# A change to a kernel

A Trainium2 kernel in raw Bass. Each change is traced through the code before it is run; then its result is given, and at the end why.

## The inputs

From the reference program:

~~~python
kernel_name = 'mk_seq_preln_d2_jaxref_r4_0a4b6d'
~~~

The reference program's inputs, by name, type and shape:

~~~text
L0_attn_x: float32 [16, 512, 256]
L0_attn_w_qkv: float32 [256, 3072]
L0_attn_w_out: float32 [1024, 256]
L0_attn_ln_g: float32 [256]
L0_attn_ln_b: float32 [256]
L0_attn_mem_beta: float32 [1, 16, 1, 1]
L0_ffn_gate_w: float32 [8, 256]
L0_ffn_correction_bias: float32 [8]
L0_ffn_Wg: float32 [8, 256, 128]
L0_ffn_Wu: float32 [8, 256, 128]
L0_ffn_Wd: float32 [8, 128, 256]
L0_ffn_Wg_s: float32 [256, 128]
L0_ffn_Wu_s: float32 [256, 128]
L0_ffn_Wd_s: float32 [128, 256]
L1_attn_ln1_g: float32 [256]
L1_attn_ln1_b: float32 [256]
L1_attn_WQ: float32 [256, 256]
L1_attn_bQ: float32 [256]
L1_attn_WK: float32 [256, 256]
L1_attn_bK: float32 [256]
L1_attn_WV: float32 [256, 256]
L1_attn_bV: float32 [256]
L1_attn_WO: float32 [256, 256]
L1_attn_bO: float32 [256]
L1_attn_Wg: float32 [256, 256]
L1_attn_bg: float32 [256]
L1_attn_A: float32 [64]
L1_attn_Bw: float32 [256, 64]
L1_attn_Cw: float32 [64, 256]
L1_attn_ln2_g: float32 [256]
L1_attn_ln2_b: float32 [256]
L1_attn_W1: float32 [256, 1024]
L1_attn_b1: float32 [1024]
L1_attn_W2: float32 [1024, 256]
L1_attn_b2: float32 [256]
L1_ffn_gate_w: float32 [8, 256]
L1_ffn_w_gate: float32 [8, 128, 256]
L1_ffn_w_up: float32 [8, 128, 256]
L1_ffn_w_down: float32 [8, 256, 128]
~~~

## The kernel

This version passes the check below. Parts that the changes do not touch are left out, as marked.

~~~python
import itertools
from contextlib import ExitStack
import concourse.bass as bass
from concourse import mybir
F32 = mybir.dt.float32
F32R = mybir.dt.float32r
BF16 = mybir.dt.bfloat16
I32 = mybir.dt.int32
ALU = mybir.AluOpType
ACT = mybir.ActivationFunctionType
AX = mybir.AxisListType
P = 128
D = 256
DC = D // P
SEQ = 512
T = SEQ // P
NSEQ = 16
EPS = 1e-5
class Order:
    def __init__(self, eng, sem):
        self.eng, self.sem, self.n, self.base, self.per = eng, sem, 0, 0, 0
    def link(self, ins):
        ins.then_inc(self.sem, 1)
        self.n += 1
        self.eng.wait_ge(self.sem, self.base + self.n)
    def step(self, it):
        if isinstance(it, int) and it == 0:
            self.start = self.n
        elif not self.per:
            self.per = self.n
        if self.per:
            self.base = self.start + it * self.per
        else:
            self.base = self.start
        self.n = 0
# ... lines 36 to 51 left out
def moe_phase(nc, name, src, dst, wg_d, wu_d, wd_d, gate_d, bias_d, lower_d, half_d, ident_d, shared):
    E = wg_d.shape[1]
    E0 = 1 if shared else 0
    NE = E - E0
# ... lines 56 to 61 left out
    with ExitStack() as ctx:
        def sb(nm, shape, dt=F32):
            return ctx.enter_context(nc.sbuf_tensor(f"{name}_{nm}", shape, dt))
        def ps(nm, shape):
            return ctx.enter_context(nc.psum_tensor(f"{name}_{nm}", shape, F32))
        def sem(nm):
            return ctx.enter_context(nc.semaphore(f"{name}_{nm}"))
# ... lines 69 to 77 left out
        half = sb("half", [P, T])
        eps = sb("eps", [P, T])
        ident = sb("ident", [P, P])
        x_in = sb("x_in", [P, 2, T, D])
# ... lines 82 to 86 left out
        stats = sb("stats", [P, T, 6])
        mv = sb("mv", [P, T, 2])
        var = sb("var", [P, T])
        rstd = sb("rstd", [P, T])
        carrier = sb("carrier", [P, 1])
# ... lines 92 to 104 left out
        cw = sb("cw", [P, 2, T, NE])
# ... lines 106 to 109 left out
        loaded = sem("loaded")
        split = sem("split")
        x_loaded = sem("x_loaded")
        var_ready = sem("var_ready")
        rstd_ready = sem("rstd_ready")
# ... lines 115 to 131 left out
        dve_order = sem("dve_order")
        pool_order = sem("pool_order")
# ... lines 134 to 136 left out
        block = ctx.enter_context(nc.Block())
        @block.sync
        def _(sp):
            sp.dma_start(x_in[:, 0], src_v[0]).then_inc(x_loaded, 16)
            sp.dma_start(wgu_raw[:, 0, :], wg_d.rearrange("p e c i -> p (e c i)")).then_inc(loaded, 16)
            sp.dma_start(wgu_raw[:, 1, :], wu_d.rearrange("p e c i -> p (e c i)")).then_inc(loaded, 16)
            sp.dma_start(wd_raw[:], wd_d.rearrange("p e d -> p (e d)")).then_inc(loaded, 16)
            sp.dma_start(gate[:], gate_d).then_inc(loaded, 16)
            sp.dma_start(lower[:], lower_d).then_inc(loaded, 16)
            sp.dma_start(half[:], half_d).then_inc(loaded, 16)
            sp.dma_start(ident[:], ident_d).then_inc(loaded, 16)
            if shared:
                sp.dma_start(bias[:], bias_d).then_inc(loaded, 16)
            def body(it, par):
                if not last_step(it):
                    sp.wait_ge(var_ready, it + 1)
                    if not first_step(it):
                        sp.wait_ge(acc_done, (it - 1) * T * E + T)
                    sp.dma_start(x_in[:, 1 - par], sequence(src_v, it + 1)).then_inc(x_loaded, 16)
                sp.wait_ge(acc_done, (it + 1) * T * E)
                sp.dma_start(sequence(dst_v, it), acc[:]).then_inc(stored, 16)
            steps(sp, body)
            sp.wait_ge(stored, 16 * NSEQ)
        @block.gpsimd
        def _(pool):
            order = Order(pool, pool_order)
            pool.wait_ge(loaded, 16 * LOADS)
            order.link(nc.gpsimd.memset(eps[:], EPS))
            def body(it, par):
                order.step(it)
                pool.wait_ge(var_ready, it + 1)
                order.link(nc.gpsimd.tensor_tensor(var[:], mv[:, :, 1], eps[:], ALU.add))
                nc.gpsimd.tensor_tensor(rstd[:], var[:], half[:], ALU.pow).then_inc(rstd_ready, 1)
            steps(pool, body)
        @block.scalar
        def _(act):
# ... lines 173 to 232 left out
        def _(dve):
            order = Order(dve, dve_order)
            link = order.link
            nc.vector.memset(carrier[:], 0.0)
            def stats_of(it, par):
                dve.wait_ge(x_loaded, (it + 1) * 16)
# ... lines 239 to 244 left out
                last.then_inc(var_ready, 1)
            def normalise(it, par):
                dve.wait_ge(rstd_ready, it + 1)
# ... lines 248 to 252 left out
            def ranks(a, n):
                for t in range(T):
                    me = a[:, t, 0:n].unsqueeze(2).to_broadcast([P, n, n])
                    other = a[:, t, 0:n].unsqueeze(1).to_broadcast([P, n, n])
# ... lines 257 to 276 left out
            def weights_top4(it, par):
# ... lines 278 to 281 left out
                nc.vector.scalar_tensor_tensor(cw[:, par], cw[:, par], 2.5, total[:].unsqueeze(2).to_broadcast([P, T, NE]), ALU.mult, ALU.mult).then_inc(routed, 1)
# ... lines 283 to 294 left out
            def lo_sub(it, par):
                dve.wait_ge(hi_ready, it + 1)
                nc.vector.tensor_tensor(xT_lo[:, par], xT[:], xT_hi[:, par].bitcast(F32), ALU.subtract).then_inc(lo_ready, 1)
# ... lines 298 to 304 left out
            def h_lo_sub(it, par, e):
# ... lines 306 to 309 left out
                nc.vector.tensor_tensor(h_lo[:, k, :], h_sb[:, k, :], h_hi[:, k, :].bitcast(F32), ALU.subtract).then_inc(hlo_ready, 1)
            def accumulate(it, par, e):
                for t in range(T):
# ... lines 313 to 321 left out
                    else:
                        nc.vector.scalar_tensor_tensor(acc[:, t, :], y_ps[:, t, :], cw[:, par, t, e - E0:e - E0 + 1], into, ALU.mult, ALU.add).then_inc(acc_done, 1)
# ... lines 324 to 327 left out
            nc.vector.tensor_tensor(wd_lo[:].rearrange("p e d -> p (e d)"), wd_raw[:], wd_hi[:].bitcast(F32).rearrange("p e d -> p (e d)"), ALU.subtract).then_inc(split, 1)
# ... lines 329 to 373 left out
        def _(pe):
# ... lines 375 to 413 left out
            pe.wait_ge(loaded, 16 * LOADS)
# ... lines 415 to 438 left out
SEG = 32
SEGS = SEQ // SEG
PAIRS = HEADS // 2
# ... lines 442 to 453 left out
    def __init__(self, sem, count, at=lambda i: True, step=1):
        self.sem, self.step, self.seen = sem, step, {}
# ... lines 456 to 463 left out
def attn0_phase(nc, x, out, wqk_d, wv_d, wo_d, lng_d, lnb_d, beta_heads_d, cos_d, sin_d, window_d, half_d, ident_d):
    NB = NSEQ // BSEQ
    N = NB * GROUPS * SEGS
    NR = NB * QUADS
    FIRST = -12
    sems = []
    with ExitStack() as ctx:
        def sb(nm, shape, dt=F32, c=ctx):
            return c.enter_context(nc.sbuf_tensor(f"a_{nm}", shape, dt))
        def ps(nm, shape):
            return ctx.enter_context(nc.psum_tensor(f"a_{nm}", shape, F32))
        def sem(nm):
            sems.append(nc.alloc_semaphore(f"a_{nm}"))
            return sems[-1]
# ... lines 478 to 480 left out
        wqk = [sb(f"wqk_{h}", [P, 2, PAIRS, DC, P], F32R) for h in ("hi", "lo")]
        wv = [sb(f"wv_{h}", [P, DC, HEADS * DH], F32R) for h in ("hi", "lo")]
        wo = [sb(f"wo_{h}", [P, PAIRS, D], F32R) for h in ("hi", "lo")]
        loaded = sem("loaded")
        hi_split = sem("hi_split")
        lo_split = sem("lo_split")
        with ExitStack() as c1:
# ... lines 488 to 490 left out
            block = c1.enter_context(nc.Block())
# ... lines 492 to 494 left out
            def _(sp):
                sp.dma_start(wqk_raw[:], wqk_d).then_inc(loaded, 16)
                sp.dma_start(wv_raw[:], wv_d).then_inc(loaded, 16)
                sp.dma_start(wo_raw[:], wo_d).then_inc(loaded, 16)
            @block.scalar
            def _(act):
                act.wait_ge(loaded, 48)
                for hi, lo, raw in flat:
                    nc.scalar.copy(hi, raw).then_inc(hi_split, 1)
            @block.vector
            def _(dve):
                dve.wait_ge(loaded, 48)
                for n, (hi, lo, raw) in enumerate(flat):
                    dve.wait_ge(hi_split, n + 1)
                    nc.vector.tensor_tensor(lo, raw, hi.bitcast(F32), ALU.subtract).then_inc(lo_split, 1)
# ... lines 510 to 515 left out
        window = sb("window", [P, SEG])
        maskb = sb("maskb", [P, T, SEG], BF16)
        identb = sb("identb", [P, P], BF16)
        ident = sb("ident", [P, P])
        half = sb("half", [P, T])
        eps = sb("eps", [P, T])
        carrier = sb("carrier", [P, 1])
# ... lines 523 to 526 left out
        stats = sb("stats", [P, T, DC, 6])
        mv = sb("mv", [P, T, 2])
        lnt = sb("lnt", [P, 4, T])
        rstd = sb("rstd", [P, T])
        shift = sb("shift", [P, T])
        xT_hl = [sb(f"xT_{h}", [P, QUADS, DC, SEQ], F32R) for h in ("hi", "lo")]
        acc = sb("acc", [P, QUADS, T, D])
        raw = sb("raw", [P, 3, 2, SEQ])
# ... lines 535 to 551 left out
        o_hl = [sb(f"o_{h}", [P, PU, P], F32R) for h in ("hi", "lo")]
# ... lines 553 to 577 left out
        const_in = sem("const_in")
# ... lines 579 to 581 left out
        var_ready = Signal(sem("var_ready"), NR)
        rstd_ready = Signal(sem("rstd_ready"), NR)
# ... lines 584 to 626 left out
        dve_order = sem("dve_order")
        pool_order = sem("pool_order")
        CONSTS = 8
# ... lines 630 to 634 left out
        block = ctx.enter_context(nc.Block())
        @block.sync
        def _(sp):
            for dst, src in ((lng, lng_d), (lnb, lnb_d), (beta, beta_heads_d), (cos, cos_d), (sin, sin_d), (window, window_d), (half, half_d), (ident, ident_d)):
                sp.dma_start(dst[:], src).then_inc(const_in, 16)
# ... lines 640 to 653 left out
            def swaps(m):
                if not 0 <= m < N:
                    return
                for a, (raw_ready, rope_ready, swapped) in enumerate(((rawq_ready, qrope_ready, qswapped), (rawk_ready, krope_ready, kswapped))):
                    raw_ready.wait(sp, m)
                    rope_ready.wait(sp, m - 1)
                    for h in range(2):
                        for e in range(2):
                            to, fr = 64 * h + 32 * e, 64 * h + 32 * (1 - e)
                            sp.dma_start(swap[to:to + 32, a], raw[fr:fr + 32, m % 3, a]).then_inc(swapped.sem, 16)
# ... lines 664 to 674 left out
        def _(pool):
            order = Order(pool, pool_order)
            link = order.link
            pool.wait_ge(const_in, 16 * CONSTS)
            link(nc.gpsimd.memset(eps[:], EPS))
            def inverse_deviations(r):
                var_ready.wait(pool, r)
                link(nc.gpsimd.tensor_tensor(lnt[:, 0], mv[:, :, 1], eps[:], ALU.add))
                link(nc.gpsimd.tensor_tensor(lnt[:, 1], lnt[:, 0], half[:], ALU.pow))
                link(nc.gpsimd.tensor_tensor(lnt[:, 2], lnt[:, 1], lnt[:, 1], ALU.mult))
                link(nc.gpsimd.tensor_tensor(lnt[:, 0], lnt[:, 2], mv[:, :, 1], ALU.mult))
                link(nc.gpsimd.tensor_tensor(lnt[:, 2], lnt[:, 0], eps[:], ALU.add))
                link(nc.gpsimd.tensor_tensor(lnt[:, 3], lnt[:, 2], half[:], ALU.pow))
                nc.gpsimd.tensor_scalar(lnt[:, 0], mv[:, :, 0], -1.0, None, ALU.mult)
                link(nc.gpsimd.tensor_tensor(rstd[:], lnt[:, 1], lnt[:, 3], ALU.mult))
                rstd_ready.by(nc.gpsimd.tensor_tensor(shift[:], lnt[:, 0], rstd[:], ALU.mult))
            def rotate(m):
                if not 0 <= m < N:
                    return
                segments = lambda ap: ap.rearrange("p (w i) -> p w i", i=SEG)
                table = lambda a: a[:].unsqueeze(1).to_broadcast([P, SEQ // SEG, SEG])
                q, k = (segments(raw[:, m % 3, a]) for a in range(2))
                q_sw, k_sw = (segments(swap[:, a]) for a in range(2))
                qswapped.wait(pool, m)
                nc.gpsimd.tensor_tensor(q_sw, q_sw, table(sin), ALU.mult)
                s_ready.wait(pool, m)
                link(nc.gpsimd.tensor_tensor(q, q, table(cos), ALU.mult))
                qrope_ready.by(nc.gpsimd.tensor_tensor(q, q, q_sw, ALU.add))
                kswapped.wait(pool, m)
                nc.gpsimd.tensor_tensor(k_sw, k_sw, table(sin), ALU.mult)
                link(nc.gpsimd.tensor_tensor(k, k, table(cos), ALU.mult))
                krope_ready.by(nc.gpsimd.tensor_tensor(k, k, k_sw, ALU.add))
            for n in STEPS:
                rotate(n + 4)
                if n - 2 in bases:
                    inverse_deviations(bases[n - 2])
        @block.scalar
        def _(act):
            act.wait_ge(const_in, 16 * CONSTS)
# ... lines 714 to 752 left out
            def normalise(r):
                rstd_ready.wait(act, r)
# ... lines 755 to 776 left out
        def _(dve):
            order = Order(dve, dve_order)
# ... lines 779 to 784 left out
            dve.wait_ge(const_in, 16 * CONSTS)
            nc.vector.tensor_copy(identb[:], ident[:])
            nc.vector.tensor_copy(maskb[:], window[:].unsqueeze(1).to_broadcast([P, T, SEG])).then_inc(setup, 1)
            dve.wait_ge(setup, 2)
            link(nc.vector.tensor_scalar(keep[:], beta[:], -1.0, 1.0, ALU.mult, ALU.add))
            def norm(r):
                xln_in.wait(dve, r)
                for t in range(T):
                    for c in range(DC):
                        ins = nc.vector.bn_stats(stats[:, t, c], x_ln[:, c, t])
                link(ins)
                nc.vector.memset(carrier[:], 0.0)
                for t in range(T):
                    ins = nc.vector.bn_aggr(mv[:, t], stats[:, t].rearrange("p c s -> p (c s)"))
                var_ready.by(ins)
# ... lines 800 to 861 left out
            def softmax_sum(n):
                if 0 <= n < N:
# ... lines 864 to 867 left out
                    nc.vector.tensor_tensor(ssum[:], ssum[:], keep[:, g * HU:(g + 1) * HU], ALU.mult).then_inc(dve_order, 1)
                    order.n += 1
            def softmax_end(n):
                if 0 <= n < N:
                    dve.wait_ge(dve_order, order.n)
# ... lines 873 to 910 left out
        def _(pe):
            pe.wait_ge(const_in, 16 * CONSTS)
            pe.wait_ge(setup, 2)
            pe.wait_ge(lo_split, 3)
# ... lines 915 to 1059 left out
            def project_out(n):
# ... lines 1061 to 1068 left out
                for j in range(PU):
                    ins = three(nc, bank_a[:, 0:D], [h[:, j] for h in o_hl], [w[:, g * PU + j] for w in wo], j == 0, j == PU - 1)
# ... lines 1071 to 1092 left out
KB = 2 * P
STATE = 64
DFF = 4 * D
MF = DFF // P
LAG_T, LAG_P = 3, 5
ROWS = 32
OC = H1 * ROWS // P
def attn1_phase(nc, x, out, wqk_d, wvg_d, bw_d, cw_d, wo_d, w1_d, w2_d, spread_d, cols_d, rows_d, b1_d, a_d, window_d, half_d, ident_d):
    x_v = x.rearrange("(n t p) d -> n p t d", t=T, p=P)
    out_v = out.rearrange("(n t p) d -> n p t d", t=T, p=P)
    with ExitStack() as ctx:
        def sb(nm, shape, dt=F32, c=ctx):
            return c.enter_context(nc.sbuf_tensor(f"c_{nm}", shape, dt))
        def ps(nm, shape):
            return ctx.enter_context(nc.psum_tensor(f"c_{nm}", shape, F32))
        def sem(nm):
            return ctx.enter_context(nc.semaphore(f"c_{nm}"))
        def halves(nm, shape):
            return [sb(f"{nm}_{h}", shape, F32R) for h in ("hi", "lo")]
        wqk = halves("wqk", [P, DC, 2 * D])
        wvg = halves("wvg", [P, DC, 2 * D])
        bw = halves("bw", [P, DC, P])
        cw = halves("cw", [P, D])
        wo = halves("wo", [P, OC, D])
# ... lines 1117 to 1148 stand in the diff
        a = sb("a", [P, 1])
# ... lines 1150 to 1167 stand in the diff
        q4 = sb("q4", [P, PAIRS1, SEQ], F32R)
        k4 = sb("k4", [P, PAIRS1, 2, SEQ], F32R)
        v = sb("v", [P, T, H1, ROWS])
        gate = sb("gate", [P, T, D])
        state = sb("state", [P, SEQ])
        state_hl = sb("state_hl", [P, SEQ], F32R)
        nmax = sb("nmax", [P, 4, 2])
        prob = sb("prob", [P, 4, 2, KB])
# ... lines 1176 to 1191 left out
        ff = sb("ff", [P, 2, SEQ])
        hn = ff[:].rearrange("p a (b d) -> p (a b) d", d=D)
        ff_hl = hT_hl
        s_ps = ps("s_ps", [P, 2, 2, KB])
# ... lines 1196 to 1199 left out
        oT = [bank.rearrange("p (g q) -> p g q", q=P) for bank in (o_ps[:], ab_ps[:, 0]) * 2]
        y_ps = s_ps[:].rearrange("p s h k -> p (s h) k")
        s_bank = [s_ps[:, k].rearrange("p h k -> p (h k)") for k in range(2)]
        in_ps = [ab_ps[:, 1], ab_ps[:, 0], s_bank[0], s_bank[1]]
        in_order = ((0, 1), (0, 0), (1, 1), (1, 0))
# ... lines 1205 to 1215 stand in the diff
        hhi_ready = sem("hhi_ready")
        hlo_ready = sem("hlo_ready")
        q_in_psum = sem("q_in_psum")
        zeroed = sem("zeroed")
        qhi_ready = sem("qhi_ready")
# ... lines 1221 to 1255 left out
        h2lo_ready = sem("h2lo_ready")
        ff_in_psum = sem("ff_in_psum")
        ff_ready = sem("ff_ready")
        ffhi_ready = sem("ffhi_ready")
        fflo_ready = sem("fflo_ready")
# ... lines 1261 to 1269 stand in the diff
                body(it)
        def keys_of(i):
            return slice(0 if i else P, KB)
        def head_of(j, h):
            return 2 * j + h
        def place(it, j):
            return (it * PAIRS1 + j) % STAGES, (it * PAIRS1 + j) // STAGES
        def blocks_of(i):
# ... lines 1278 to 1286 stand in the diff
                sp.dma_start(x_in[:], sequence(x_v, it)).then_inc(x_loaded, 16)
            def move_keys(it, j):
                r, use = place(it, j)
                sp.wait_ge(k4_ready, it * PAIRS1 + j + 1)
                for h in range(2):
                    rows_ = slice(h * P // 2, (h + 1) * P // 2)
                    sp.dma_start(k4[rows_, j, h].bitcast(F32), stage[r][rows_].bitcast(F32)).then_inc(k4_moved[r], 16)
            for j in range(HELD):
                move_keys(0, j)
            def body(it):
                for j in range(HELD, PAIRS1):
                    move_keys(it, j)
                if not last_step(it):
                    load(it + 1)
                    for j in range(HELD):
                        move_keys(it + 1, j)
                sp.wait_ge(result_ready, (it + 1) * T)
                sp.dma_start(sequence(out_v, it), res[:]).then_inc(stored, 16)
            bodies(sp, body)
            sp.wait_ge(stored, 16 * NSEQ)
        @block.gpsimd
        def _(pool):
# ... lines 1309 to 1315 stand in the diff
                order.link(nc.gpsimd.tensor_tensor(lnt[:, 1], lnt[:, 0], half[:], ALU.pow))
                order.link(nc.gpsimd.tensor_tensor(lnt[:, 2], lnt[:, 1], lnt[:, 1], ALU.mult))
                order.link(nc.gpsimd.tensor_tensor(lnt[:, 0], lnt[:, 2], mv[:, :, 1], ALU.mult))
                order.link(nc.gpsimd.tensor_tensor(lnt[:, 2], lnt[:, 0], eps[:], ALU.add))
                order.link(nc.gpsimd.tensor_tensor(lnt[:, 3], lnt[:, 2], half[:], ALU.pow))
                nc.gpsimd.tensor_tensor(lnt[:, 4], lnt[:, 1], lnt[:, 3], ALU.mult).then_inc(rstd_ready, 1)
            def inverse_deviation2(it):
                pool.wait_ge(var2_ready, it + 1)
                order.link(nc.gpsimd.tensor_tensor(lnt2[:, 0], mv2[:, :, 1], eps[:], ALU.add))
                nc.gpsimd.tensor_tensor(lnt2[:, 1], lnt2[:, 0], half[:], ALU.pow).then_inc(rstd2_ready, 1)
            def residuals(it):
                after(pool, h2T_in_psum, it * DC)
                for t in range(T):
                    last = nc.gpsimd.tensor_tensor(xb[:, t], x_in[:, t], rows[:, 2], ALU.add)
                for t in range(T):
                    last = nc.gpsimd.tensor_scalar(y[:, t], x_in[:, t], mv[:, t, 0:1], lnt[:, 1, t:t + 1], ALU.subtract, ALU.mult)
                last.then_inc(xb_ready, 1)
            def normalise(it, n):
# ... lines 1334 to 1336 left out
                nc.gpsimd.tensor_tensor(p, p, inv[:, n % 4].unsqueeze(2).to_broadcast([P, 2, KB])[:, :, keys_of(i)], ALU.mult).then_inc(norm_ready, 1)
            def mix_difference(it, t):
                pool.wait_ge(mix_copied, it * T + t + 1)
                link(nc.gpsimd.tensor_tensor(t1[:], mixed[:, 1], mixed[:, 0], ALU.subtract))
# ... lines 1341 to 1349 left out
                    after(pool, h2T_in_psum, it * DC)
                nc.gpsimd.tensor_tensor(x1[:, t], t1[:], y[:, t], ALU.add).then_inc(x1_done, 1)
            def mix_residual(it, t):
                pool.wait_ge(x1_done, it * T + t + 1)
                if t == 0:
# ... lines 1355 to 1361 stand in the diff
                for n in range(NS):
                    normalise(it, n)
                    if n in range(18, 23) or n in range(26, 31):
                        mix[(n - 18) % 8](it, (n - 18) // 8)
                    if n == 16 and not last_step(it):
                        inverse_deviations(it + 1)
# ... lines 1368 to 1374 left out
        @block.scalar
        def _(act):
            act.wait_ge(const_in, 16 * CONSTS)
            act.wait_ge(const_ready, 1)
            def h_hi(it, c):
                act.wait_ge(hT_ready, it * DC + c + 1)
                after(act, in_in_psum, it)
                nc.scalar.copy(hT_hl[0][:, c], hT[:, c]).then_inc(hhi_ready, 1)
            def qk_hi(it, a, m):
                act.wait_ge(q_in_psum, (it * 2 + a) * DC + 2 - m)
                after(act, k4_in_psum, it * PAIRS1)
                nc.scalar.activation(qk_hl[a][0][:, m], in_ps[in_order.index((a, m))], ACT.Identity, bias=(bq, bk)[a][:, m:m + 1]).then_inc(qhi_ready, 1)
            def q4_copy(it, j):
                act.wait_ge(q4_in_psum, it * PAIRS1 + j + 1)
                after(act, s_ready, it * NS)
                nc.scalar.copy(q4[:, j], q4_ps[j]).then_inc(q4_ready, 1)
# ... lines 1391 to 1393 left out
            def state_hi(it):
                act.wait_ge(state_ready, it + 1)
                after(act, mix_in_psum, it * T)
                nc.scalar.copy(state_hl[:], state[:]).then_inc(statehi_ready, 1)
# ... lines 1398 to 1406 left out
            def pT_copy(it, n):
# ... lines 1408 to 1412 left out
                nc.scalar.copy(pT[:, n % 2, :, b[0]:2], t_ps[:, n % 2, :, b[0]:2]).then_inc(pT_ready, 1)
            def mix_copy(it, t):
                act.wait_ge(mix_in_psum, it * T + t + 1)
                after(act, x1_done, it * T + t)
                nc.scalar.copy(mixed[:], c_ps[:]).then_inc(mix_copied, 1)
            def ao_hi(it, t):
# ... lines 1419 to 1424 left out
                nc.scalar.copy(aoT_hl[0][:], oT[t]).then_inc(aohi_ready, 1)
            def h2_hi(it, c):
                act.wait_ge(h2T_ready, it * DC + c + 1)
                after(act, ff_in_psum, it * MF)
                nc.scalar.copy(h2T_hl[0][:, c], h2T[:, c]).then_inc(h2hi_ready, 1)
            def gelu(it, m):
# ... lines 1431 to 1434 left out
                nc.scalar.activation(ff[:, m % 2], ab_ps[:, m % 2], ACT.Gelu, bias=b1[:, m:m + 1]).then_inc(ff_ready, 1)
            def ff_hi(it, m):
                act.wait_ge(ff_ready, it * MF + m + 1)
                after(act, y_in_psum, it * MF + m - 1)
                nc.scalar.copy(ff_hl[0][:, m % 2], ff[:, m % 2]).then_inc(ffhi_ready, 1)
# ... lines 1440 to 1450 left out
            def body(it):
# ... lines 1452 to 1473 left out
                nc.scalar.activation(table[:], b1[:, 0:1], ACT.Gelu)
# ... lines 1475 to 1486 left out
                if not last_step(it):
                    q4_copy(it + 1, 2)
                    nc.scalar.activation(table[:], b1[:, 0:1], ACT.Exp)
            bodies(act, body)
        @block.vector
        def _(dve):
            order = Order(dve, dve_order)
            link = order.link
            nc.vector.memset(v[:, :, 1:H1, DH1:ROWS], 0.0)
            nc.vector.memset(v[:, :, 0, DH1 + 1:ROWS], 0.0)
            nc.vector.memset(v[:, :, 0, DH1:DH1 + 1], 1.0)
            nc.vector.memset(ff[:].rearrange("p a b -> p (a b)"), 0.0).then_inc(zeroed, 1)
            dve.wait_ge(zeroed, 1)
            for half_, other in ((slice(P // 2, P), 0), (slice(0, P // 2), 1)):
                for j in range(0, PAIRS1, 2):
                    nc.vector.tensor_copy(k4[half_, j:j + 2, other], ff[half_])
            dve.wait_ge(const_in, 16 * CONSTS)
            nc.vector.tensor_copy(identb[:], ident[:])
            nc.vector.tensor_copy(maskb[:], window[:].unsqueeze(1).to_broadcast([P, 2, KB])).then_inc(const_ready, 1)
            def norm(it):
                dve.wait_ge(x_loaded, 16 * (it + 1))
                after(dve, xb_ready, it)
                for t in range(T):
                    last = nc.vector.bn_stats(stats[:, t], x_in[:, t])
                link(last)
                nc.vector.memset(carrier[:], 0.0)
                for t in range(T):
                    last = nc.vector.bn_aggr(mv[:, t], stats[:, t])
                last.then_inc(var_ready, 1)
            def hn_of(it):
                dve.wait_ge(rstd_ready, it + 1)
                after(dve, hT_in_psum, it * DC)
                for t in range(T):
                    last = nc.vector.tensor_scalar(hn[:, t], x_in[:, t], mv[:, t, 0:1], lnt[:, 4, t:t + 1], ALU.subtract, ALU.mult)
                last.then_inc(hn_ready, 1)
            def affine(it, c, src, dst, g, b, waits, done):
                dve.wait_ge(waits, it * DC + c + 1)
                nc.vector.tensor_scalar(dst[:, c], src, g[:, c:c + 1], b[:, c:c + 1], ALU.mult, ALU.add).then_inc(done, 1)
            def h_affine(it, c):
                affine(it, c, ab_ps[:, 1], hT, ln1_g, ln1_b, hT_in_psum, hT_ready)
            def h_lo(it, c):
                dve.wait_ge(hhi_ready, it * DC + c + 1)
                nc.vector.tensor_tensor(hT_hl[1][:, c], hT[:, c], hT_hl[0][:, c].bitcast(F32), ALU.subtract).then_inc(hlo_ready, 1)
            def qk_lo(it, a, m):
                dve.wait_ge(qhi_ready, (it * 2 + a) * DC + 2 - m)
                nc.vector.scalar_tensor_tensor(qk_hl[a][1][:, m], in_ps[in_order.index((a, m))], (bq, bk)[a][:, m:m + 1], qk_hl[a][0][:, m].bitcast(F32), ALU.add, ALU.subtract).then_inc(qlo_ready, 1)
            def values_gates(it, t):
# ... lines 1534 to 1537 left out
                nc.vector.tensor_tensor(v[:, t, :, 0:DH1], heads(in_ps[t][:, 0:D]), heads(rows[:, 0]), ALU.add)
                nc.vector.tensor_tensor(gate[:, t], in_ps[t][:, D:2 * D], rows[:, 1], ALU.add).then_inc(vg_ready, 1)
# ... lines 1540 to 1551 left out
            def state_lo(it):
                dve.wait_ge(statehi_ready, it + 1)
                up = slice(STATE, P)
                nc.vector.tensor_tensor(state_hl[up], state[up], state_hl[up].bitcast(F32), ALU.subtract).then_inc(statelo_ready, 1)
# ... lines 1556 to 1565 left out
            def ao_lo(it, t):
                dve.wait_ge(aohi_ready, it * T + t + 1)
                nc.vector.tensor_tensor(aoT_hl[1][:], oT[t], aoT_hl[0][:].bitcast(F32), ALU.subtract).then_inc(aolo_ready, 1)
            def stats2_of(it, t):
                dve.wait_ge(x1_done, it * T + t + 1)
                last = nc.vector.bn_stats(stats2[:, t], x1[:, t])
# ... lines 1572 to 1576 left out
            def norm2(it):
                nc.vector.memset(carrier[:], 0.0)
                for t in range(T):
                    last = nc.vector.bn_aggr(mv2[:, t], stats2[:, t])
                last.then_inc(var2_ready, 1)
            def h2n_of(it):
                dve.wait_ge(rstd2_ready, it + 1)
                dve.wait_ge(res_ready, (it + 1) * T)
                for t in range(T):
                    last = nc.vector.tensor_scalar(x1[:, t], x1[:, t], mv2[:, t, 0:1], lnt2[:, 1, t:t + 1], ALU.subtract, ALU.mult)
                last.then_inc(h2n_ready, 1)
            def h2_lo(it, c):
                dve.wait_ge(h2hi_ready, it * DC + c + 1)
                nc.vector.tensor_tensor(h2T_hl[1][:, c], h2T[:, c], h2T_hl[0][:, c].bitcast(F32), ALU.subtract).then_inc(h2lo_ready, 1)
            def ff_lo(it, m):
                dve.wait_ge(ffhi_ready, it * MF + m + 1)
                nc.vector.tensor_tensor(ff_hl[1][:, m % 2], ff[:, m % 2], ff_hl[0][:, m % 2].bitcast(F32), ALU.subtract).then_inc(fflo_ready, 1)
            def result_of(it, t):
                if t == 0:
                    dve.wait_ge(y_in_psum, (it + 1) * MF)
# ... lines 1597 to 1603 stand in the diff
            for c in range(DC):
                h_lo(0, c)
            for part in in_order:
                qk_lo(0, *part)
            for t in range(T):
# ... lines 1609 to 1612 left out
            def body(it):
                order.step(it)
                more = not last_step(it)
                k4_copy(it, HELD)
                for n in range(NS + 1):
# ... lines 1618 to 1631 left out
                    if not last_step(it):
                        if n == 12:
                            norm(it + 1)
# ... lines 1635 to 1656 left out
                for c in range(DC):
                    affine(it, c, tab[c], h2T, ln2_g, ln2_b, h2T_in_psum, h2T_ready)
# ... lines 1659 to 1670 left out
                    k4_copy(it + 1, 2)
                for t in range(T):
                    result_of(it, t)
            bodies(dve, body)
        @block.tensor
# ... lines 1676 to 1682 stand in the diff
                return last
            tab = [t_ps[:, c].rearrange("p h b q -> p (h b q)") for c in range(DC)]
            def h_transposes(it, c):
                if c == 0:
                    pe.wait_ge(hn_ready, it + 1)
# ... lines 1688 to 1695 left out
            def queries_keys(it, n):
# ... lines 1697 to 1703 left out
                feature_major(wqk, slice(a * D + m * P, a * D + (m + 1) * P), hT_hl, in_ps[n]).then_inc(q_in_psum, 1)
            def spread_qk(it, j):
# ... lines 1706 to 1710 left out
                for a, (bank, full, free) in enumerate(((q4_ps[j], q4_in_psum, q4_ready), (k4_ps[j], k4_in_psum, k4_ready))):
# ... lines 1712 to 1715 left out
                    for half_ in range(2):
                        last = nc.tensor.matmul(bank, spread[:, jj, 2 * a + half_], qk_hl[a][half_][:, c], start=(half_ == 0), stop=(half_ == 1))
                    last.then_inc(full, 1)
            def values_gates(it, t):
                pe.wait_ge(qlo_ready, it * 2 * DC + t + 1)
                tok = slice(t * P, (t + 1) * P)
                for c in range(DC):
                    last = three(nc, in_ps[t], [h[:, c, tok] for h in hT_hl], [w[:, c] for w in wvg], c == 0, c == DC - 1)
                last.then_inc(vg_in_psum, 1)
            def state_input(it):
                after(pe, mix_copied, it * T)
                feature_major(bw, slice(0, P), hT_hl, c_ps[:].rearrange("p a d -> p (a d)")).then_inc(in_in_psum, 1)
# ... lines 1728 to 1790 left out
            def mlp1(it, m):
# ... lines 1792 to 1798 left out
                feature_major(w1, slice(m * P, (m + 1) * P), h2T_hl, ab_ps[:, m % 2]).then_inc(ff_in_psum, 1)
# ... lines 1800 to 1869 left out
ROW = D + 4
SCALE_COL, SHIFT_COL, ID_COL = D, D + 1, D + 2
def top1_phase(nc, src, dst, wgu_d, wd_d, gate_d, ident_d, half_d, tri_d, table_d):
# ... lines 1873 to 1876 left out
    RING = 6
    HELD = 4
    XR = 12
# ... lines 1880 to 1882 left out
    with ExitStack() as ctx:
        def sb(nm, shape, dt=F32):
            return ctx.enter_context(nc.sbuf_tensor(f"d_{nm}", shape, dt))
        def ps(nm, shape):
            return ctx.enter_context(nc.psum_tensor(f"d_{nm}", shape, F32))
        def sem(nm):
            return ctx.enter_context(nc.semaphore(f"d_{nm}"))
        wgu_raw = sb("wgu_raw", [P, DC * NE1 * D])
        wd_raw = sb("wd_raw", [P, NE1 * D])
        wgu = [sb(f"wgu_{h}", [P, DC, NE1 * D], F32R) for h in ("hi", "lo")]
        wd = [sb(f"wd_{h}", [P, NE1 * D], F32R) for h in ("hi", "lo")]
        gate = sb("gate", [P, DC, NE1])
        ident = sb("ident", [P, P])
        half = sb("half", [P, T])
        tri = sb("tri", [P, P])
        TABLE = 2 * NE1 + NSEQ * T + NB + NSEQ * T
        table = sb("table", [P, TABLE])
# ... lines 1900 to 1902 left out
        eps = sb("eps", [P, T])
        carrier = sb("carrier", [P, 1])
        blank = sb("blank", [P, ROW])
        rows = sb("rows", [P, RING, T, ROW])
        xn = sb("xn", [P, T, D])
        xT = sb("xT", [P, DC, SEQ])
        stats = sb("stats", [P, T, 6])
        mv = sb("mv", [P, HELD, T, 2])
# ... lines 1911 to 1928 left out
        which = sb("which", [P, NB])
# ... lines 1930 to 1933 left out
        xb = sb("xb", [P, XR, ROW])
        xs = sb("xs", [P, 2, D])
        xs_hl = [sb(f"xsT_{h}", [P, 2, D], F32R) for h in ("hi", "lo")]
        act_g = sb("act_g", [P, 2, P])
        h_tok = sb("h_tok", [P, 2, P])
        h_hl = [sb(f"h_{h}", [P, 2, P], F32R) for h in ("hi", "lo")]
# ... lines 1940 to 1946 left out
        before = [hT_ps[:, k, 0:T * NE1].rearrange("p (t e) -> p t e", e=NE1) for k in range(2)]
# ... lines 1948 to 1952 left out
        loaded = sem("loaded")
# ... lines 1954 to 1957 left out
        x_loaded = RingSignal([sem(f"x_loaded{i}") for i in range(RING)], 16)
        var_ready = seq_signal("var_ready")
        rstd_ready = seq_signal("rstd_ready")
# ... lines 1961 to 1985 left out
        dve_order = sem("dve_order")
        pool_order = sem("pool_order")
# ... lines 1988 to 1990 left out
        block = ctx.enter_context(nc.Block())
        @block.sync
        def _(sp):
            def load(s):
                scattered.wait(sp, s - RING)
                x_loaded.by(sp.dma_start(rows[:, s % RING, :, 0:D], src_v[s]), s)
            load(0)
            for dst_, src_ in ((gate[:], gate_d), (ident[:], ident_d), (half[:], half_d), (tri[:], tri_d), (table[:], table_d)):
                sp.dma_start(dst_, src_).then_inc(loaded, 16)
            for s in range(1, min(RING, NSEQ)):
                load(s)
            for dst_, src_ in ((wgu_raw[:], wgu_d), (wd_raw[:], wd_d)):
                sp.dma_start(dst_, src_).then_inc(weights_in, 16)
            sp.wait_ge(ready, 1)
            sp.dma_start(sorted_rows[REGIONS:REGIONS + P], blank[:]).then_inc(blanked, 16)
            for s in range(RING, NSEQ):
                load(s)
            sp.wait_ge(counts_known, 1)
            for e in range(NE1):
                at = sp.value_load(rest_i[0:1, e:e + 1], min_val=0, max_val=REGIONS - P)
                sp.dma_start(sorted_rows[bass.ds(at, P)], blank[:]).then_inc(rest_blanked, 16)
            sp.wait_ge(planned, 1)
            sp.wait_ge(blanked, 16)
            sp.wait_ge(rest_blanked, 16 * NE1)
            for s in range(max(NSEQ - RING, 0), NSEQ):
                scattered.wait(sp, s)
            for k in range(NB):
                y_ready.wait(sp, k - XR)
                at = sp.value_load(first_i[0:1, k:k + 1], min_val=0, max_val=REGIONS)
                xb_loaded.by(sp.dma_start(xb[:, k % XR], sorted_rows[bass.ds(at, P)]), k)
            for k in range(NB - YR, NB):
                stored.wait(sp, k)
        @block.gpsimd
        def _(pool):
            order = Order(pool, pool_order)
            link = order.link
            link(nc.gpsimd.memset(eps[:], EPS))
            pool.wait_ge(loaded, 16 * LOADS)
            def inverse_deviations(s):
                var_ready.wait(pool, s)
                link(nc.gpsimd.tensor_tensor(var[:], mv[:, s % HELD, :, 1], eps[:], ALU.add))
                placed.wait(pool, s - HELD)
                link(nc.gpsimd.tensor_tensor(rstd[:, s % HELD], var[:], half[:], ALU.pow))
                xn_ready.wait(pool, s - 2)
                link(nc.gpsimd.tensor_tensor(shift[:, s % 2], mv[:, s % HELD, :, 0], rstd[:, s % HELD], ALU.mult))
                rstd_ready.by(nc.gpsimd.tensor_scalar(shift[:, s % 2], shift[:, s % 2], -1.0, None, ALU.mult))
            def scatter(s):
                placed.wait(pool, s)
                for t in range(T):
                    scattered.by(nc.gpsimd.indirect_dma_start(
                        out=sorted_rows[:, :], out_offset=bass.IndirectOffsetOnAxis(ap=index[:, s % RING, t:t + 1], axis=0),
                        in_=rows[:, s % RING, t, :], in_offset=None, bounds_check=REGIONS - 1, oob_is_err=False), s)
            inverse_deviations(0)
            for s in range(NSEQ + 3):
                if s + 1 < NSEQ:
                    inverse_deviations(s + 1)
                if s >= 3:
                    scatter(s - 3)
            for k in range(NB):
                y_ready.wait(pool, k)
                stored.by(nc.gpsimd.indirect_dma_start(
                    out=dst[:, :], out_offset=bass.IndirectOffsetOnAxis(ap=out_i[:, k % YR, :], axis=0),
                    in_=y[:, k % YR, :], in_offset=None, bounds_check=N - 1, oob_is_err=False), k)
        @block.scalar
        def _(act):
            def normalise(s):
                rstd_ready.wait(act, s)
# ... lines 2058 to 2070 left out
            for s in range(NSEQ + 1):
# ... lines 2072 to 2077 left out
                if s == 1:
                    act.wait_ge(weights_in, 32)
                    nc.scalar.copy(wgu[0][:].rearrange("p c i -> p (c i)"), wgu_raw[:])
                    nc.scalar.copy(wd[0][:], wd_raw[:]).then_inc(split, 1)
# ... lines 2082 to 2107 left out
        def _(dve):
            order = Order(dve, dve_order)
# ... lines 2110 to 2115 left out
            def stats_of(s):
                x_loaded.wait(dve, s)
                placed.wait(dve, s - HELD)
                rstd_ready.wait(dve, s - HELD)
# ... lines 2120 to 2171 left out
            def low_halves():
                dve.wait_ge(split, 1)
                nc.vector.tensor_tensor(wgu[1][:].rearrange("p c i -> p (c i)"), wgu_raw[:], wgu[0][:].bitcast(F32).rearrange("p c i -> p (c i)"), ALU.subtract)
                nc.vector.tensor_tensor(wd[1][:], wd_raw[:], wd[0][:].bitcast(F32), ALU.subtract).then_inc(split, 1)
            stats_of(0)
            dve.wait_ge(loaded, 16 * LOADS)
# ... lines 2178 to 2216 left out
        def _(pe):
            pe.wait_ge(loaded, 16 * LOADS)
# ... lines 2219 to 2298 left out
    return dict(half_d=np.full((P, T), -0.5, np.float32), ident_d=np.eye(P, dtype=np.float32))
def attn0_layout(w_qkv, w_out, ln_g, ln_b, mem_beta):
# ... lines 2301 to 2309 left out
    return dict(
        wqk_d=qk, wv_d=by_chunks(w_qkv[:, 2 * inner:]), wo_d=w_out.reshape(PAIRS, P, D).transpose(1, 0, 2).reshape(P, -1),
        lng_d=ln_g.reshape(DC, P).T, lnb_d=ln_b.reshape(DC, P).T, beta_heads_d=np.broadcast_to(mem_beta.reshape(1, HEADS), (P, HEADS)),
        cos_d=np.tile(np.cos(angles), (4, 1)).astype(f32), sin_d=np.concatenate([-sines, sines, -sines, sines]),
        window_d=np.where(np.arange(SEG)[None, :] <= part[:, None] % SEG, 0, -1e30).astype(f32), **common_tables())
# ... lines 2315 to 2320 left out
def ffn1_layout(gate_w, w_gate, w_up, w_down):
# ... lines 2322 to 2326 left out
    table = np.concatenate([
# ... lines 2328 to 2336 left out
def attn1_layout(ln1_g, ln1_b, WQ, bQ, WK, bK, WV, bV, WO, bO, Wg, bg, A, Bw, Cw, ln2_g, ln2_b, W1, b1, W2, b2):
# ... lines 2338 to 2340 left out
    spread = np.zeros((P, 4, 4, P), f32)
# ... lines 2342 to 2347 left out
    wo = np.pad(WO.reshape(H1, DH1, D), ((0, 0), (0, ROWS - DH1), (0, 0)))
    wo[0, DH1] = bO
    q, k = np.arange(P)[:, None], np.arange(P)[None, :]
    window = np.concatenate([np.where(k > q, 0, -1e30), np.where(k <= q, 0, -1e30)], 1).astype(f32)
    return dict(
        wqk_d=by_chunks(np.concatenate([WQ, WK], 1)), wvg_d=by_chunks(np.concatenate([WV, Wg], 1)),
        bw_d=by_chunks(np.concatenate([Bw, Bw], 1)), cw_d=np.concatenate([Cw, Cw]), wo_d=wo.reshape(OC, P, D).transpose(1, 0, 2).reshape(P, -1), spread_d=spread.reshape(P, -1), w1_d=by_chunks(W1),
        w2_d=W2.reshape(MF, P, D).transpose(1, 0, 2).reshape(P, -1),
        cols_d=np.concatenate([by_feature(ln1_g), by_feature(ln1_b), by_feature(bQ), by_feature(bK), by_feature(ln2_g), by_feature(ln2_b)], 1),
        rows_d=np.broadcast_to(np.stack([bV, bg, b2]), (P, 3, D)), b1_d=b1.reshape(MF, P).T, a_d=np.concatenate([A, A])[:, None],
        window_d=window, **common_tables())
# ... lines 2359 to 2379 left out
~~~

## The check

Each version is built for the chip and then run in the instruction-level simulator with its race detector on. The run must end, and the outputs must be finite and agree with the reference within bounds. A version can fail by a data race, a semaphore race, a deadlock, NaN or inf, wrong values, a read of memory that it has not written, or a refusal by the build. The simulator fills memory that was never written with NaN and refuses most reads of bytes that still belong to an earlier tile. The race detector takes semaphore waits and drains, with what follows from them, as order. Queue order serves between TensorE's matmuls and transposes, except in the row-tile case below; on another engine it does not order a compute instruction's write after an earlier compute instruction's read, whatever the distance. It also counts as data races, when nothing orders them, two engines on one PSUM bank and 32-partition quadrant, reads included; two matmuls from different row tiles of one tiling mode into one bank and quadrant; and two Pool instructions in which different Q7 cores both read or both write the same 16 partitions, the cores being counted from each operand's start partition. A wait on an engine's compute instruction covers its earlier compute instructions. Most reads of SBUF or PSUM bytes last written under another tensor's name are refused, padding included.

## Change 1, to the kernel above

~~~diff
--- before.py
+++ after.py
@@ -1117,32 +1117,8 @@
         w1 = halves("w1", [P, DC, DFF])
         w2 = halves("w2", [P, MF, D])
         spread = sb("spread", [P, 4, 4, P], F32R)
-        loaded = sem("loaded")
         hi_split = sem("hi_split")
         lo_split = sem("lo_split")
-        with ExitStack() as c1:
-            block = c1.enter_context(nc.Block())
-            parts = []
-            for n, (w, src) in enumerate(((wqk, wqk_d), (wvg, wvg_d), (bw, bw_d), (cw, cw_d), (wo, wo_d), (w1, w1_d), (w2, w2_d))):
-                hi, lo = [h[:] if len(h.shape) == 2 else h[:].rearrange("p c i -> p (c i)") for h in w]
-                parts.append((hi, lo, sb(f"raw{n}", [P, src.shape[1]], c=c1), src))
-            spread_raw = sb("spread_raw", [P, 16 * P], c=c1)
-            @block.sync
-            def _(sp):
-                sp.dma_start(spread_raw[:], spread_d).then_inc(loaded, 16)
-                for hi, lo, raw, src in parts:
-                    sp.dma_start(raw[:], src).then_inc(loaded, 16)
-            @block.scalar
-            def _(act):
-                act.wait_ge(loaded, 16 * (len(parts) + 1))
-                nc.scalar.copy(spread[:].rearrange("p a b m -> p (a b m)"), spread_raw[:])
-                for hi, lo, raw, src in parts:
-                    nc.scalar.copy(hi, raw[:]).then_inc(hi_split, 1)
-            @block.vector
-            def _(dve):
-                for n, (hi, lo, raw, src) in enumerate(parts):
-                    dve.wait_ge(hi_split, n + 1)
-                    nc.vector.tensor_tensor(lo, raw[:], hi.bitcast(F32), ALU.subtract).then_inc(lo_split, 1)
         cols = sb("cols", [P, 12])
         rows = sb("rows", [P, 3, D])
         b1 = sb("b1", [P, MF])
@@ -1150,18 +1126,78 @@
         half = sb("half", [P, T])
         eps = sb("eps", [P, T])
         ident = sb("ident", [P, P])
-        identb = sb("identb", [P, P], BF16)
         window = sb("window", [P, KB])
-        maskb = sb("maskb", [P, 2, KB], BF16)
         carrier = sb("carrier", [P, 1])
-        table = sb("table", [P, 1])
-        ln1_g, ln1_b, bq, bk, ln2_g, ln2_b = (cols[:, n * 2:n * 2 + 2] for n in range(6))
         x_in = sb("x_in", [P, T, D])
-        y = sb("y", [P, T, D])
-        xb = sb("xb", [P, T, D])
         stats = sb("stats", [P, T, 6])
         mv = sb("mv", [P, T, 2])
         lnt = sb("lnt", [P, 5, T])
+        const_in = sem("const_in")
+        x_loaded = sem("x_loaded")
+        var_ready = sem("var_ready")
+        rstd_ready = sem("rstd_ready")
+        dve_order = sem("dve_order")
+        pool_order = sem("pool_order")
+        CONSTS = 7
+        first_pool = sem("first_pool")
+        first_stats = sem("first_stats")
+        with ExitStack() as c1:
+            block = c1.enter_context(nc.Block())
+            parts = []
+            for n, (w, src) in enumerate(((wqk, wqk_d), (wvg, wvg_d), (bw, bw_d), (cw, cw_d), (wo, wo_d), (w1, w1_d), (w2, w2_d))):
+                hi, lo = [h[:] if len(h.shape) == 2 else h[:].rearrange("p c i -> p (c i)") for h in w]
+                parts.append((hi, lo, sb(f"raw{n}", [P, src.shape[1]], c=c1), src, sem(f"raw_loaded{n}")))
+            spread_raw = sb("spread_raw", [P, 16 * P], c=c1)
+            spread_loaded = sem("spread_loaded")
+            @block.sync
+            def _(sp):
+                sp.dma_start(x_in[:], x_v[0]).then_inc(x_loaded, 16)
+                for dst, src in ((half, half_d), (cols, cols_d), (rows, rows_d), (b1, b1_d), (a, a_d), (ident, ident_d), (window, window_d)):
+                    sp.dma_start(dst[:], src).then_inc(const_in, 16)
+                for hi, lo, raw, src, raw_loaded in parts:
+                    sp.dma_start(raw[:], src).then_inc(raw_loaded, 16)
+                sp.dma_start(spread_raw[:], spread_d).then_inc(spread_loaded, 16)
+            @block.scalar
+            def _(act):
+                for hi, lo, raw, src, raw_loaded in parts:
+                    act.wait_ge(raw_loaded, 16)
+                    nc.scalar.copy(hi, raw[:]).then_inc(hi_split, 1)
+            @block.gpsimd
+            def _(pool):
+                link = Order(pool, first_pool).link
+                link(nc.gpsimd.memset(eps[:], EPS))
+                pool.wait_ge(const_in, 16 * CONSTS)
+                pool.wait_ge(var_ready, 1)
+                link(nc.gpsimd.tensor_tensor(lnt[:, 0], mv[:, :, 1], eps[:], ALU.add))
+                link(nc.gpsimd.tensor_tensor(lnt[:, 1], lnt[:, 0], half[:], ALU.pow))
+                link(nc.gpsimd.tensor_tensor(lnt[:, 2], lnt[:, 1], lnt[:, 1], ALU.mult))
+                link(nc.gpsimd.tensor_tensor(lnt[:, 0], lnt[:, 2], mv[:, :, 1], ALU.mult))
+                link(nc.gpsimd.tensor_tensor(lnt[:, 2], lnt[:, 0], eps[:], ALU.add))
+                link(nc.gpsimd.tensor_tensor(lnt[:, 3], lnt[:, 2], half[:], ALU.pow))
+                nc.gpsimd.tensor_tensor(lnt[:, 4], lnt[:, 1], lnt[:, 3], ALU.mult).then_inc(rstd_ready, 1)
+                pool.wait_ge(spread_loaded, 16)
+                nc.gpsimd.tensor_copy(spread[:].rearrange("p a b m -> p (a b m)"), spread_raw[:]).then_inc(lo_split, 1)
+            @block.vector
+            def _(dve):
+                nc.vector.memset(carrier[:], 0.0)
+                dve.wait_ge(x_loaded, 16)
+                for t in range(T):
+                    last = nc.vector.bn_stats(stats[:, t], x_in[:, t])
+                last.then_inc(first_stats, 1)
+                dve.wait_ge(first_stats, 1)
+                nc.vector.memset(carrier[:], 0.0)
+                for t in range(T):
+                    last = nc.vector.bn_aggr(mv[:, t], stats[:, t])
+                last.then_inc(var_ready, 1)
+                for n, (hi, lo, raw, src, raw_loaded) in enumerate(parts):
+                    dve.wait_ge(hi_split, n + 1)
+                    nc.vector.tensor_tensor(lo, raw[:], hi.bitcast(F32), ALU.subtract).then_inc(lo_split, 1)
+        identb = sb("identb", [P, P], BF16)
+        maskb = sb("maskb", [P, 2, KB], BF16)
+        table = sb("table", [P, 1])
+        ln1_g, ln1_b, bq, bk, ln2_g, ln2_b = (cols[:, n * 2:n * 2 + 2] for n in range(6))
+        y = sb("y", [P, T, D])
+        xb = sb("xb", [P, T, D])
         hT = sb("hT", [P, DC, SEQ])
         hT_hl = halves("hT", [P, DC, SEQ])
         qk_hl = [halves(n, [P, DC, SEQ]) for n in ("q", "k")]
@@ -1205,11 +1241,7 @@
         HELD = 3
         q4_ps = [o_ps[:] if j < HELD else ab_ps[:, 0] for j in range(PAIRS1)]
         k4_ps = [c_ps[:].rearrange("p a d -> p (a d)") if j < HELD else ab_ps[:, 1] for j in range(PAIRS1)]
-        const_in = sem("const_in")
         const_ready = sem("const_ready")
-        x_loaded = sem("x_loaded")
-        var_ready = sem("var_ready")
-        rstd_ready = sem("rstd_ready")
         hn_ready = sem("hn_ready")
         hT_in_psum = sem("hT_in_psum")
         hT_ready = sem("hT_ready")
@@ -1261,9 +1293,6 @@
         y_in_psum = sem("y_in_psum")
         result_ready = sem("result_ready")
         stored = sem("stored")
-        dve_order = sem("dve_order")
-        pool_order = sem("pool_order")
-        CONSTS = 7
         block = ctx.enter_context(nc.Block())
         def bodies(eng, body):
             for it in range(NSEQ):
@@ -1278,9 +1307,6 @@
             return range(0 if i else 1, 2)
         @block.sync
         def _(sp):
-            for dst, src in ((cols, cols_d), (rows, rows_d), (b1, b1_d), (a, a_d), (half, half_d), (ident, ident_d), (window, window_d)):
-                sp.dma_start(dst[:], src).then_inc(const_in, 16)
-            sp.dma_start(x_in[:], x_v[0]).then_inc(x_loaded, 16)
             def load(it):
                 sp.wait_ge(hn_ready, it)
                 sp.wait_ge(xb_ready, it)
@@ -1309,7 +1335,6 @@
             order = Order(pool, pool_order)
             link = order.link
             pool.wait_ge(const_in, 16 * CONSTS)
-            order.link(nc.gpsimd.memset(eps[:], EPS))
             def inverse_deviations(it):
                 pool.wait_ge(var_ready, it + 1)
                 order.link(nc.gpsimd.tensor_tensor(lnt[:, 0], mv[:, :, 1], eps[:], ALU.add))
@@ -1355,7 +1380,6 @@
                     after(pool, stored, it * 16)
                 nc.gpsimd.tensor_tensor(res[:, t], x1[:, t], xb[:, t], ALU.add).then_inc(res_ready, 1)
             mix = (mix_difference, mix_gated, mix_sum, mix_x1, mix_residual)
-            inverse_deviations(0)
             residuals(0)
             def body(it):
                 order.step(it)
@@ -1597,7 +1621,6 @@
                     dve.wait_ge(res_ready, (it + 1) * T)
                 nc.vector.tensor_tensor(res[:, t], y_ps[:, t], res[:, t], ALU.add).then_inc(result_ready, 1)
             tab = [t_ps[:, c].rearrange("p h b q -> p (h b q)") for c in range(DC)]
-            norm(0)
             hn_of(0)
             for c in range(DC):
                 h_affine(0, c)
@@ -1676,7 +1699,7 @@
         def _(pe):
             pe.wait_ge(const_in, 16 * CONSTS)
             pe.wait_ge(const_ready, 1)
-            pe.wait_ge(lo_split, 7)
+            pe.wait_ge(lo_split, 8)
             def transpose_chunk(src, dst, c):
                 for t in range(T):
                     last = nc.tensor.transpose(dst[:, t * P:(t + 1) * P], src[:, t, c * P:(c + 1) * P], ident[:])
~~~

### Trace

1. The diff, in order.
 - Hunk 1 drops `loaded` and the old staging block.
 - Hunk 2 moves `half`, `eps`, `carrier`, `x_in`, `stats`, `mv`, `lnt`, `window` and six semaphores ahead of a new staging block. That block has per-weight `raw_loaded{n}`, `spread_loaded`, `first_pool` and `first_stats`. It runs the first sequence's statistics on VectorE and deviations on Pool. Pool also copies `spread`. `identb`, `maskb`, `table`, `y` and `xb` are allocated afterwards.
 - Hunks 3 and 4 remove the old semaphore lines.
 - Hunk 5 removes the constant and `x_in` DMAs from the main sync stream.
 - Hunk 6 removes the `eps` memset, and hunk 7 removes `inverse_deviations(0)`.
 - Hunk 8 removes `norm(0)` before `hn_of(0)` on VectorE.
 - Hunk 9 raises the TensorE wait on `lo_split` from 7 to 8.

2. Staging loads. Does each read of a raw buffer follow its DMA? ACT does `act.wait_ge(raw_loaded, 16)` per weight, and each semaphore has one DMA, so 16 means landed. VectorE waits `hi_split` at n + 1 and inherits that load: 1 for `wqk`, 4 for `cw`, 7 for `w2`. Pool waits `spread_loaded` at 16 before reading `spread_raw`. All three are ordered.

3. `lo_split` now counts two engines: seven VectorE increments and one from Pool's `tensor_copy`. The only wait shown on it is 8, and 8 is also the total, so no subset can satisfy it. TensorE therefore sees every low half and `spread`. Pool's copy stays within SBUF, fp32 to F32R, and both operands start at partition 0.

4. First statistics. `dve.wait_ge(x_loaded, 16)` precedes four `bn_stats`. `first_stats` reaches 1 on the last and is waited on before the second `carrier` memset and `bn_aggr`. Pool waits `var_ready` at 1. Its `first_pool` chain waits 1 for `eps`, then 2 through 7 for the six linked operations; the write of `lnt[:, 4]` raises `rstd_ready` to 1. The `half` input is covered by `const_in` at 7 × 16 = 112. The Trainium skill's GPSIMD page says consecutive Pool instructions are no barrier between cores, but each dependency here is waited on.

5. Counts carried into the main block. `norm(1)` waits `x_loaded` at 32 and raises `var_ready` to 2, which `inverse_deviations(1)` needs; `rstd_ready` then reaches 2. For a middle trip, 8, the waits are 9 × 16 = 144 and 9. For trip 15 they are 256 and 16. `Order.step(0)` stores whatever count preceded it, so losing the preliminary links changes `start` consistently.

6. Pool prologue. `residuals(0)` reads `x_in`, `mv`, `lnt[:, 1]` and `rows`. Pool's earlier wait on `var_ready` carries VectorE's wait on `x_loaded`, `lnt[:, 1]` was linked, and `const_in` is awaited again. These bytes keep their tensor names. This closes.

7. VectorE prologue, where `norm(0)` disappeared. The removed function held `dve.wait_ge(x_loaded, 16)` and `link(last)`, the latter a wait of VectorE on its own completed `bn_stats`, which also covered every earlier VectorE instruction. A further wait, `rstd_ready` at 1 in `hn_of(0)`, formerly came from Pool after this block's own `bn_aggr`. What depended on those waits?

8. The remaining main-block stream on VectorE is as follows.
 - The last initial memset clears `ff` and raises `zeroed`; `dve.wait_ge(zeroed, 1)` follows.
 - `nc.vector.tensor_copy(k4[half_, j:j + 2, other], ff[half_])` runs for `slice(64, 128)` and then `slice(0, 64)`. Each instruction reads both 512-element rows of `ff` on its 64 partitions, 4 KiB per partition. None increments a semaphore.
 - `dve.wait_ge(const_in, 112)` waits on DMAs issued in the staging block, not on these copies.
 - `identb` and `maskb` are written; the latter increments `const_ready`, but the printed VectorE code does not wait on it.
 - Only definitions follow, then `hn_of(0)`.

9. `hn` is `ff[:].rearrange("p a (b d) -> p (a b) d", d=D)`, shape [128, 4, 256], exactly the bytes of `ff`. At t = 0 `hn_of(0)` writes elements 0 to 255 of `ff[:, 0]` on all 128 partitions, and at t = 3 elements 256 to 511 of `ff[:, 1]`. Does any wait place the `k4` copies before these writes? `dve.wait_ge(rstd_ready, 1)` is met by the staging block, before the copies are issued. `after(dve, hT_in_psum, it * DC)` has target 0 and orders nothing for trip 0. `zeroed` was incremented before the copies. `const_in` has no edge from them.

10. Only queue order is left between the copies' reads of `ff` and the writes through `hn`. The check states that VectorE queue order does not order a write after an earlier read at any distance. The Trainium skill's VectorE page likewise describes the DRAIN as a start-to-start gap and not a visibility fence. The overlap is exact and independent of timing: copy from `ff[0:64]` and `ff[64:128]`, then `tensor_scalar` into `hn[:, 0]`.

11. Remaining places. Seven raw buffers add 4 + 4 + 1 + 1 plus `wo`, 8 and 8 KiB, with 8 KiB for `spread_raw`; the newly overlapping constants and `x_in` add under 12 KiB, so space is not a near limit in the staging block. The `a` tensor exists before its DMA is traced. Staging has no cyclic wait. `carrier` is rewritten in `norm(1)` only after a link.

12. Staging itself, the carried counts and the eight-way split count close. The unordered pair in steps 8 to 10 is present on every schedule in the first prologue of this phase, and its values would probably be right, so the detector meets it first. The forecast is a data race between the VectorE `k4` zero copies reading `ff` and `hn_of(0)` writing the same bytes, exposed by removing `norm(0)` with its self-wait.

Verdict before the run: it fails with a data race (chance of passing: 6 in 100).

### Result

The version failed with a data race.

~~~text
RaceCondition: Single-core race (core 0)
WRITE(c_ff) without proper synchronization with prior op READ(c_ff) which is DVE instruction #4239, but this WRITE is only synchronized with DVE instructions through #4235.
Prior Instruction I-50448 : DVE TensorCopy out=[dt.float32r@c_k4_set+530432:[[8192, 64], [1024, 2], [1, 512]]] in=[dt.float32@c_ff_set+65536:[[1024, 64], [1, 1024]]] 
Current Instruction I-50457 : DVE TensorScalarPtr wait:S[c_rstd_ready]>=1 out=[dt.float32@c_ff_set:[[1024, 128], [1, 256]]] in=[dt.float32@c_x_in_set:[[1024, 128], [1, 256]], dt.float32@c_mv_set:[[8, 128], [1, 1]], dt.float32@c_lnt_set+16:[[20, 128], [1, 1]]] op0=AluOpType.subtract reverse0=False op1=AluOpType.mult reverse1=False apply_transpose=False is_tensor_scalar_addr=False is_scalar_tensor_tensor=False is_tensor_tensor_scan=False negate_second_output=False 
~~~

## Trying a fix

Steps 8 to 10 found it: READ #4239 is the upper-half `k4` copy at `j` = 6 (530432 = 64 × 8192 + 6144), and `hn_of(0)` is ordered only through #4235, the `ff` memset. A repair needs a wait covering all eight copies; `const_ready` follows them.

~~~diff
--- before.py
+++ after.py
@@ -1622,4 +1622,5 @@
                 nc.vector.tensor_tensor(res[:, t], y_ps[:, t], res[:, t], ALU.add).then_inc(result_ready, 1)
             tab = [t_ps[:, c].rearrange("p h b q -> p (h b q)") for c in range(DC)]
+            dve.wait_ge(const_ready, 1)
             hn_of(0)
             for c in range(DC):
~~~

The `maskb` copy raises `const_ready` to 1 after all eight `k4` copies on VectorE, and a wait on it covers those earlier instructions, so every read of `ff` precedes the writes through `hn`. No count or space total changes, and the producer depends only on `const_in`, so no cycle arises. The remaining risk is a second fault hidden behind the first, such as Pool's staging copy or reused raw bytes; the carried counts appear sound. Chance of passing: 88 in 100.

The patched version stopped with an error in the simulator.

~~~text
RuntimeError: Attempt to update semaphore #123 d_pool_order but uncleared and last updated by b_pool_order
~~~

### A second try, on top of the first

The first fault is gone: the run now reaches the `d` phase, where a fault that the race hid shows. Semaphore #123, last updated by `b_pool_order`, is updated as `d_pool_order` with no clear between. Hunk 1 removes one semaphore, `loaded`; hunk 2 adds ten: seven `raw_loaded{n}`, `spread_loaded`, `first_pool` and `first_stats`. The `c` phase thus holds nine more, which likely pushes the numbering of `d` round onto numbers `b` freed; the allocator is not printed. A repair can give back nearly all nine. `pool_order` and `dve_order` can serve staging, with counts 7 and 1 carried into the main `Order` objects; `spread_raw` can join `const_in`; the weights need two semaphores, each awaited at its full total, since one counted DMA by DMA would race.

~~~diff
--- before.py
+++ after.py
@@ -1139,7 +1139,6 @@
         dve_order = sem("dve_order")
         pool_order = sem("pool_order")
-        CONSTS = 7
-        first_pool = sem("first_pool")
-        first_stats = sem("first_stats")
+        CONSTS = 8
+        raw_sems = [sem(f"raw_loaded{i}") for i in range(2)]
         with ExitStack() as c1:
             block = c1.enter_context(nc.Block())
@@ -1147,23 +1146,21 @@
             for n, (w, src) in enumerate(((wqk, wqk_d), (wvg, wvg_d), (bw, bw_d), (cw, cw_d), (wo, wo_d), (w1, w1_d), (w2, w2_d))):
                 hi, lo = [h[:] if len(h.shape) == 2 else h[:].rearrange("p c i -> p (c i)") for h in w]
-                parts.append((hi, lo, sb(f"raw{n}", [P, src.shape[1]], c=c1), src, sem(f"raw_loaded{n}")))
+                parts.append((hi, lo, sb(f"raw{n}", [P, src.shape[1]], c=c1), src, raw_sems[n // 4]))
             spread_raw = sb("spread_raw", [P, 16 * P], c=c1)
-            spread_loaded = sem("spread_loaded")
             @block.sync
             def _(sp):
                 sp.dma_start(x_in[:], x_v[0]).then_inc(x_loaded, 16)
-                for dst, src in ((half, half_d), (cols, cols_d), (rows, rows_d), (b1, b1_d), (a, a_d), (ident, ident_d), (window, window_d)):
+                for dst, src in ((half, half_d), (cols, cols_d), (rows, rows_d), (b1, b1_d), (a, a_d), (ident, ident_d), (window, window_d), (spread_raw, spread_d)):
                     sp.dma_start(dst[:], src).then_inc(const_in, 16)
                 for hi, lo, raw, src, raw_loaded in parts:
                     sp.dma_start(raw[:], src).then_inc(raw_loaded, 16)
-                sp.dma_start(spread_raw[:], spread_d).then_inc(spread_loaded, 16)
             @block.scalar
             def _(act):
                 for hi, lo, raw, src, raw_loaded in parts:
-                    act.wait_ge(raw_loaded, 16)
+                    act.wait_ge(raw_loaded, 16 * sum(part[4] is raw_loaded for part in parts))
                     nc.scalar.copy(hi, raw[:]).then_inc(hi_split, 1)
             @block.gpsimd
             def _(pool):
-                link = Order(pool, first_pool).link
+                link = Order(pool, pool_order).link
                 link(nc.gpsimd.memset(eps[:], EPS))
                 pool.wait_ge(const_in, 16 * CONSTS)
@@ -1176,5 +1173,4 @@
                 link(nc.gpsimd.tensor_tensor(lnt[:, 3], lnt[:, 2], half[:], ALU.pow))
                 nc.gpsimd.tensor_tensor(lnt[:, 4], lnt[:, 1], lnt[:, 3], ALU.mult).then_inc(rstd_ready, 1)
-                pool.wait_ge(spread_loaded, 16)
                 nc.gpsimd.tensor_copy(spread[:].rearrange("p a b m -> p (a b m)"), spread_raw[:]).then_inc(lo_split, 1)
             @block.vector
@@ -1184,6 +1180,6 @@
                 for t in range(T):
                     last = nc.vector.bn_stats(stats[:, t], x_in[:, t])
-                last.then_inc(first_stats, 1)
-                dve.wait_ge(first_stats, 1)
+                last.then_inc(dve_order, 1)
+                dve.wait_ge(dve_order, 1)
                 nc.vector.memset(carrier[:], 0.0)
                 for t in range(T):
@@ -1335,4 +1331,5 @@
             order = Order(pool, pool_order)
             link = order.link
+            order.n = 7
             pool.wait_ge(const_in, 16 * CONSTS)
             def inverse_deviations(it):
@@ -1517,4 +1514,5 @@
             order = Order(dve, dve_order)
             link = order.link
+            order.n = 1
             nc.vector.memset(v[:, :, 1:H1, DH1:ROWS], 0.0)
             nc.vector.memset(v[:, :, 0, DH1 + 1:ROWS], 0.0)
~~~

The `c` phase falls from nine extra semaphores to one, so `d_pool_order` should again get a number free of `b`. The load totals are 64, 48 and 128, each awaited in full, and the order counts resume at 7 and 1, as they stood before the change. The risk is that the unprinted allocator has no room even for one more, or that a left-out line depends on the old numbering. Chance of passing: 77 in 100.

The patched version passed the check.

The last run confirms that the race on `ff` and the stop at #123 are gone; the patched version was not run on a chip. It cures the race, though the wait on `const_ready` also takes in the `identb` and `maskb` copies. For the stop at #123 it adds no clear; it only holds fewer semaphores. It gives up one load semaphore per weight and makes Pool's deviations await `spread_raw`. The allocator is a guess: no run shows that "nearly all nine" had to go or that the weights "need two". No hunk of that try was run alone.

## Why change 1 failed

The deciding rule is in the check: queue order on VectorE does not order a write after an earlier read. Before the change, `link(last)` in `norm(0)` stood between the copies and `hn_of(0)`, so its completion wait covered the copies too.

The second fault has its rule in its message: an update is refused on a semaphore that is uncleared and last updated under another name.

The wait on `const_ready` is a real cure. The Trainium skill gives VectorE a strict FIFO, and the stale data that it measures between two VectorE instructions comes in reads after writes; here a write follows a read. With the `identb` and `maskb` copies in between, harm on a chip is unlikely (not run).

The trace in hindsight. The forecast was right, and by the real cause; steps 7 to 10 decided it, and they hold. It did not foresee the second fault: step 11 counts space but not the semaphores that hunk 2 adds.

Recounted: the Pool chain waits 1 to 7, `lo_split` totals 7 + 1 = 8, and the raw buffers with `spread_raw` take 38 KiB.

Step 9 leans on the body of `after`, which is left out; the message shows only the `rstd_ready` wait on the writer. The doubts closed in steps 2 to 6 are not settled by the first failure. The patched version passes in the simulator with the wait for 8 and the counts of `x_loaded`, `var_ready` and `rstd_ready` kept, but it regroups the load semaphores and sets the `Order` counts to 7 and 1.

To carry over. When a prologue call moves to an earlier block, list the waits that leave with it, and those whose increment moves with it (here `link(last)`, and `rstd_ready` at 1 through Pool). Check every buffer, aliases included (here `hn` over `ff`), for conflicting accesses that only those waits had ordered; a semaphore wait already met earlier orders nothing issued since. Count the semaphores that the move adds as well, since a later phase may be given a number that was not cleared.
